# Separate fill and use counts for the two shared PSUM banks in the ScalarE stream of the pipelined attention sequence

A Trainium2 kernel in raw Bass, reviewed for correctness before it was run.

## The reference

~~~python
import numpy as np
import jax
import jax.numpy as jnp
def _softmax(x, axis=-1):
    return jax.nn.softmax(x, axis=axis)
def _gelu(x):
    return jax.nn.gelu(x, approximate=True)
def _silu(x):
    return jax.nn.silu(x)
def _sigmoid(x):
    return jax.nn.sigmoid(x)
def _layernorm(x, axis=-1, eps=1e-05):
    m = jnp.mean(x, axis=axis, keepdims=True)
    v = jnp.var(x, axis=axis, keepdims=True)
    return (x - m) / jnp.sqrt(v + eps)
def _scatter_add(tgt, idx, src, axis=0):
    return tgt.at[idx].add(src)
def _segment_sum(src, seg, n):
    return jax.ops.segment_sum(src, seg, n)
kernel_name = 'mk_macaron_d1_jaxref_r4_82ab8d'
def setup_inputs(seed: int=0):
    np.random.seed(seed)
    _w = jnp.asarray
    def _L0_attn_setup():
        import jax, jax.numpy as jnp
        import numpy as np
        B, T, C = (2, 512, 256)
        NHEADS = 16
        HEAD_DIM = C // NHEADS
        THETA = 10000.0
        SCALE_BASE = 512.0
        GN_EPS = 1e-05
        def _rotate_half(x):
            x1 = x[..., 0::2]
            x2 = x[..., 1::2]
            return jnp.stack([-x2, x1], axis=-1).reshape(x.shape)
        def _rope_xpos(q, k, T):
            d = q.shape[-1]
            half = jnp.arange(0, d, 2, dtype=jnp.float32)
            inv_freq = 1.0 / THETA ** (half / d)
            t = jnp.arange(T, dtype=jnp.float32)
            freqs = t[:, None] * inv_freq[None, :]
            freqs = jnp.repeat(freqs, 2, axis=-1)
            scale_vec = (half + 0.4 * d) / (1.4 * d)
            power = (t - T // 2) / SCALE_BASE
            scale = scale_vec[None, :] ** power[:, None]
            scale = jnp.repeat(scale, 2, axis=-1)
            cos, sin = (jnp.cos(freqs), jnp.sin(freqs))
            q = q * (cos * scale) + _rotate_half(q) * (sin * scale)
            k = k * (cos / scale) + _rotate_half(k) * (sin / scale)
            return (q, k)
        def _decay_mask(T):
            gamma = 1.0 - 2.0 ** (-5.0 - jnp.arange(NHEADS, dtype=jnp.float32))
            idx = jnp.arange(T)
            diff = idx[:, None] - idx[None, :]
            causal = diff >= 0
            expn = jnp.where(causal, diff, 0).astype(jnp.float32)
            return jnp.where(causal[None], gamma[:, None, None] ** expn[None], 0.0)
        key = jax.random.key(seed)
        ks = jax.random.split(key, 4)
        s = 0.02
        return {'x': jax.random.normal(ks[0], (B, T, C), jnp.float32), 'w_qkv': jax.random.normal(ks[1], (3 * C, C), jnp.float32) * s, 'w_gated': jax.random.normal(ks[2], (C, C), jnp.float32) * s, 'w_proj': jax.random.normal(ks[3], (C, C), jnp.float32) * s, 'gn_weight': jnp.ones((C,), jnp.float32), 'gn_bias': jnp.zeros((C,), jnp.float32)}
    _L0_attn_in = _L0_attn_setup()
    def _L0_ffn_setup():
        import jax, jax.numpy as jnp
        import numpy as np
        NUM_EXPERTS = 8
        TOP_K = 2
        CAPACITY_FACTOR = 1.0
        def _dispatch_compute(xf, top_expert, w1, w2, capacity):
            tokens, hs = xf.shape
            tpe = jnp.bincount(top_expert, length=NUM_EXPERTS)
            indices = jnp.argsort(top_expert)
            offsets = jnp.concatenate([jnp.zeros((1,), tpe.dtype), jnp.cumsum(tpe)[:-1]])
            slot = jnp.arange(capacity)
            pos = offsets[:, None] + slot[None, :]
            valid = slot[None, :] < tpe[:, None]
            tok_idx = indices[jnp.minimum(pos, tokens - 1)]
            xe = jnp.where(valid[..., None], xf[tok_idx], 0.0)
            h = jax.nn.gelu(jnp.einsum('ech,ehf->ecf', xe, w1), approximate=True)
            ye = jnp.einsum('ecf,efh->ech', h, w2)
            tok_safe = jnp.where(valid, tok_idx, tokens)
            out = jnp.zeros((tokens + 1, hs), xf.dtype).at[tok_safe.reshape(-1)].add(ye.reshape(-1, hs))
            return out[:tokens]
        key = jax.random.key(seed)
        k1, k2, k3, k4 = jax.random.split(key, 4)
        hs, ffn = (256, 1024)
        x = jax.random.normal(k1, (512, 2, hs), dtype=jnp.float32)
        router_w = jax.random.normal(k2, (hs, NUM_EXPERTS), dtype=jnp.float32) * hs ** (-0.5)
        w1 = jax.random.normal(k3, (NUM_EXPERTS, hs, ffn), dtype=jnp.float32) * 0.02
        w2 = jax.random.normal(k4, (NUM_EXPERTS, ffn, hs), dtype=jnp.float32) * 0.02
        bias = jnp.zeros((1, 1, hs), dtype=jnp.float32)
        return {'x': x, 'router_w': router_w, 'w1': w1, 'w2': w2, 'bias': bias}
    _L0_ffn_in = _L0_ffn_setup()
    _d = {'L0_attn_x': _L0_attn_in['x'], 'L0_attn_w_qkv': _L0_attn_in['w_qkv'], 'L0_attn_w_gated': _L0_attn_in['w_gated'], 'L0_attn_w_proj': _L0_attn_in['w_proj'], 'L0_attn_gn_weight': _L0_attn_in['gn_weight'], 'L0_attn_gn_bias': _L0_attn_in['gn_bias'], 'L0_ffn_router_w': _L0_ffn_in['router_w'], 'L0_ffn_w1': _L0_ffn_in['w1'], 'L0_ffn_w2': _L0_ffn_in['w2'], 'L0_ffn_bias': _L0_ffn_in['bias']}
    _x0 = _d['L0_attn_x']
    _d['L0_attn_x'] = jax.random.normal(jax.random.fold_in(jax.random.key(seed), 1), (8, 1024, 256), dtype=_x0.dtype)
    del _x0
    return _d
def reference(L0_attn_x, L0_attn_w_qkv, L0_attn_w_gated, L0_attn_w_proj, L0_attn_gn_weight, L0_attn_gn_bias, L0_ffn_router_w, L0_ffn_w1, L0_ffn_w2, L0_ffn_bias):
    def _L0_attn_ref(x, w_qkv, w_gated, w_proj, gn_weight, gn_bias):
        import jax, jax.numpy as jnp
        import numpy as np
        B, T, C = (2, 512, 256)
        NHEADS = 16
        HEAD_DIM = C // NHEADS
        THETA = 10000.0
        SCALE_BASE = 512.0
        GN_EPS = 1e-05
        def _rotate_half(x):
            x1 = x[..., 0::2]
            x2 = x[..., 1::2]
            return jnp.stack([-x2, x1], axis=-1).reshape(x.shape)
        def _rope_xpos(q, k, T):
            d = q.shape[-1]
            half = jnp.arange(0, d, 2, dtype=jnp.float32)
            inv_freq = 1.0 / THETA ** (half / d)
            t = jnp.arange(T, dtype=jnp.float32)
            freqs = t[:, None] * inv_freq[None, :]
            freqs = jnp.repeat(freqs, 2, axis=-1)
            scale_vec = (half + 0.4 * d) / (1.4 * d)
            power = (t - T // 2) / SCALE_BASE
            scale = scale_vec[None, :] ** power[:, None]
            scale = jnp.repeat(scale, 2, axis=-1)
            cos, sin = (jnp.cos(freqs), jnp.sin(freqs))
            q = q * (cos * scale) + _rotate_half(q) * (sin * scale)
            k = k * (cos / scale) + _rotate_half(k) * (sin / scale)
            return (q, k)
        def _decay_mask(T):
            gamma = 1.0 - 2.0 ** (-5.0 - jnp.arange(NHEADS, dtype=jnp.float32))
            idx = jnp.arange(T)
            diff = idx[:, None] - idx[None, :]
            causal = diff >= 0
            expn = jnp.where(causal, diff, 0).astype(jnp.float32)
            return jnp.where(causal[None], gamma[:, None, None] ** expn[None], 0.0)
        Bx, Tx, Cx = x.shape
        qkv = x @ w_qkv.T
        q, k, v = jnp.split(qkv, 3, axis=-1)
        def to_heads(u):
            return u.reshape(Bx, Tx, NHEADS, HEAD_DIM).transpose(0, 2, 1, 3)
        q, k, v = (to_heads(q), to_heads(k), to_heads(v))
        q, k = _rope_xpos(q, k, Tx)
        mask = _decay_mask(Tx)
        scores = jnp.einsum('bhtd,bhsd->bhts', q, k) * HEAD_DIM ** (-0.5)
        scores = scores * mask[None]
        y = jnp.einsum('bhts,bhsd->bhtd', scores, v)
        y = y.transpose(0, 2, 1, 3).reshape(Bx, Tx, Cx)
        yt = y.transpose(0, 2, 1).reshape(Bx, NHEADS, HEAD_DIM, Tx)
        mean = yt.mean(axis=(2, 3), keepdims=True)
        var = yt.var(axis=(2, 3), keepdims=True)
        yn = (yt - mean) / jnp.sqrt(var + GN_EPS)
        yn = yn.reshape(Bx, Cx, Tx)
        yn = yn * gn_weight[None, :, None] + gn_bias[None, :, None]
        yn = yn.transpose(0, 2, 1)
        out = jax.nn.silu(x @ w_gated.T) * yn
        return out @ w_proj.T
    def _L0_ffn_ref(x, router_w, w1, w2, bias):
        import jax, jax.numpy as jnp
        import numpy as np
        NUM_EXPERTS = 8
        TOP_K = 2
        CAPACITY_FACTOR = 1.0
        def _dispatch_compute(xf, top_expert, w1, w2, capacity):
            tokens, hs = xf.shape
            tpe = jnp.bincount(top_expert, length=NUM_EXPERTS)
            indices = jnp.argsort(top_expert)
            offsets = jnp.concatenate([jnp.zeros((1,), tpe.dtype), jnp.cumsum(tpe)[:-1]])
            slot = jnp.arange(capacity)
            pos = offsets[:, None] + slot[None, :]
            valid = slot[None, :] < tpe[:, None]
            tok_idx = indices[jnp.minimum(pos, tokens - 1)]
            xe = jnp.where(valid[..., None], xf[tok_idx], 0.0)
            h = jax.nn.gelu(jnp.einsum('ech,ehf->ecf', xe, w1), approximate=True)
            ye = jnp.einsum('ecf,efh->ech', h, w2)
            tok_safe = jnp.where(valid, tok_idx, tokens)
            out = jnp.zeros((tokens + 1, hs), xf.dtype).at[tok_safe.reshape(-1)].add(ye.reshape(-1, hs))
            return out[:tokens]
        sl, bs, hs = x.shape
        tokens = sl * bs
        capacity = int(CAPACITY_FACTOR * tokens / NUM_EXPERTS)
        xf = x.reshape(tokens, hs)
        scores = jax.nn.softmax(xf @ router_w, axis=-1)
        expert_weights, top_experts = jax.lax.top_k(scores, TOP_K)
        out = jnp.zeros_like(xf)
        for k in range(TOP_K):
            y = _dispatch_compute(xf, top_experts[:, k].astype(jnp.int32), w1, w2, capacity)
            out = out + y * expert_weights[:, k][:, None]
        return out.reshape(sl, bs, hs) + bias
    x = L0_attn_x
    x = x + 0.5 * _L0_ffn_ref(_layernorm(x, axis=-1), L0_ffn_router_w, L0_ffn_w1, L0_ffn_w2, L0_ffn_bias)
    x = x + _L0_attn_ref(_layernorm(x, axis=-1), L0_attn_w_qkv, L0_attn_w_gated, L0_attn_w_proj, L0_attn_gn_weight, L0_attn_gn_bias)
    x = x + 0.5 * _L0_ffn_ref(_layernorm(x, axis=-1), L0_ffn_router_w, L0_ffn_w1, L0_ffn_w2, L0_ffn_bias)
    return x
_drawn_inputs = setup_inputs
def setup_inputs(seed=0):
    import zlib
    import numpy as np
    out = dict(_drawn_inputs(seed))
    spreads = {'L0_attn_gn_weight': (1.0, 0.6), 'L0_attn_gn_bias': (0.0, 0.8), 'L0_ffn_bias': (0.0, 0.1)}
    factors = {}
    for name, (base, spread) in spreads.items():
        noise = np.random.default_rng([zlib.crc32(name.encode()), seed]).standard_normal(out[name].shape)
        drawn = base * np.exp(spread * noise) if base else spread * noise
        out[name] = jnp.asarray(drawn.astype(out[name].dtype))
    for name, factor in factors.items():
        out[name] = (out[name] * factor).astype(out[name].dtype)
    return out
~~~

## The kernel before

This version deadlocked:

~~~text
DeadlockException: Deadlock detected!
simulate(): machine quiescent with 6 timeline(s) still parked — deadlock:
  core 0 I-10837: parked on SemWait { wait: SyncWait { sync_type: semaphore, id: 219, ant_name: Some("attn_v"), wait_mode: sem_ge_reg, wait_value: None, wait_reg: Some("Activation_tmp_10834") }, receive_overhead_ns: 8 }
  core 0 I-10839: parked on DeviceAcquire { device: Engine { engine: Activation, component: WAIT_STAGE }, role: OTHER, parts: DeviceParts { mask: 65535, mode: 0 } }
  core 0 I-15875: parked on SemWait { wait: SyncWait { sync_type: semaphore, id: 246, ant_name: Some("attn_yg"), wait_mode: sem_ge_reg, wait_value: None, wait_reg: Some("DVE_tmp_13887") }, receive_overhead_ns: 11 }
  core 0 I-1682: parked on SemWait { wait: SyncWait { sync_type: semaphore, id: 246, ant_name: Some("attn_yg"), wait_mode: sem_ge_imm, wait_value: Some(2), wait_reg: None }, receive_overhead_ns: 8 }
  core 0 I-399: parked on SemWait { wait: SyncWait { sync_type: semaphore, id: 149, ant_name: Some("route1_xn"), wait_mode: sem_ge_reg, wait_value: None, wait_reg: Some("SP_tmp_396") }, receive_overhead_ns: 0 }
  core 0 I-6060: parked on SemWait { wait: SyncWait { sync_type: semaphore, id: 224, ant_name: Some("attn_vz"), wait_mode: sem_ge_reg, wait_value: None, wait_reg: Some("PE_tmp_5929") }, receive_overhead_ns: 12 }
  Core 0: ACT waits for PE, PE waits for ACT.
  The program has branches, so an instruction said to be still to come may never run.
[cut]
~~~

Parts that the change does not touch are left out, as marked.

~~~python
import numpy as np
import concourse.bass as bass
from concourse import mybir
from contextlib import ExitStack
DT = mybir.dt
ALU = mybir.AluOpType
ACT = mybir.ActivationFunctionType
AX = mybir.AxisListType
P = 128
B, T, C = 8, 1024, 256
N = B * T
NT = T // P
KC = C // P
H, D = 16, 16
HH = H // KC
E, TOPK, FF = 8, 2, 1024
CAP = N // E
FJ = FF // P
G = 512
GT = G // P
GE = 2 * CAP // G
NP = TOPK * E // 2
NG = NP * GE
SLOTS = NG * G
ROWS = N + G
EPS = 1e-5
BIG = 1.0e6
RT = TOPK * NT
CONST_COLS = dict(ident=P, before=P, causal=P, headmean=P, stateblk=C, pairsel=2, decay=KC,
# ... lines 30 to 38 left out
class Count:
    def __init__(self):
        self.n, self.shift = 0, 0
    def up(self, k=1):
        self.n += k
        return self.n + self.shift
# ... lines 45 to 49 left out
def macaron_kernel(nc, x_in, w_qkv, w_gated, w_proj, gn_w, gn_b, router_w, w1, w2, f_bias,
# ... lines 51 to 53 left out
    with ctx:
        def sb(name, shape, dt=fp32, mem=ctx):
            return mem.enter_context(nc.sbuf_tensor(name, shape, dt))
        def sems(prefix, names):
            return Names({n: ctx.enter_context(nc.semaphore(f"{prefix}_{n}")) for n in names.split()})
        acc1 = nc.dram_tensor("acc1", [ROWS, C], fp32).ap()
        xn_d = nc.dram_tensor("xn_rows", [ROWS, C], fp32).ap()
        slot_d = [nc.dram_tensor(f"slot_table{r}", [SLOTS, 2], fp32).ap() for r in range(2)]
        at, ncol = const_at()
        cst = sb("cst", [P, ncol])
        K_ = {n: cst[:, a:b] for n, (a, b) in at.items()}
# ... lines 65 to 70 left out
        W_QK, W_V, W_G, W_P = 0, 2 * C, 3 * C, 4 * C
# ... lines 72 to 122 left out
        bank = [ctx.enter_context(nc.psum_tensor(f"bank{i}", [P, 512], fp32)) for i in range(8)]
        S0 = sems("setup", "const vec rw zero acc_z out_z xn_z slot0 slot1 rope wraw wT wTh wTl bias memset base passed")
        RN = "x x_odd lnst lnmv lnrv lnrs lnnm xn xnst trp trp_r xT xT_r sm sm_r exp link pay scat scat1 sent stored half o"
        R = [sems(f"route{r}", RN) for r in range(2)]
        F = [sems(f"ffn{r}", "w1raw w2raw w1h w1l w2h w2l tab0 tab1 tab2 tab3 xe0 xe1 xT xh xl up gelu hh hl down y add")
             for r in range(2)]
        A = sems("attn", "x lnst lnmv lnrv lnrs lnnm xn qk qk_r v v_r t t_r roped vz qkT qm "
# ... lines 130 to 235 left out
        def _(pool):
# ... lines 237 to 255 left out
            FIRST, SECOND = range(NT), range(NT, RT)
# ... lines 257 to 264 left out
            def ffn(r):
# ... lines 266 to 278 left out
                def add(p, j, end):
                    if not end:
                        held(pool, f.y, p * GE * GT + (j + 1) * GT)
                    if not (isinstance(p, int) and p == 0 and j == 0):
                        held(pool, f.add, p * (GE * GT * 16) + j * GT * 16)
                    for t in range(GT):
# ... lines 285 to 295 left out
                def pair(p, last, late):
                    for j in range(GE):
                        add(p, j, last and j == GE - 1)
                        g3 = j + 3
                        if not (last and g3 >= GE):
                            gather(g3 % GE, [(tabs[g3 % GE], p * 16 + 16 * (g3 // GE) + 16), (f.xT, p * GE + j + 2)])
                        if late and late[j] is not None:
                            scatter(r, late[j], late[j] if r == 0 else 0, SECOND)
                if r == 0:
# ... lines 305 to 329 left out
            def sequence(b, tail, front, sent):
                for i in range(NT):
# ... lines 332 to 335 left out
                    if tail is not None:
# ... lines 337 to 344 left out
                        if OUT_AT[i][-1:] == (NT - 1,):
                            residual_power(tail)
                    if front is not None and STATS_AT[i][-1:] == (NT - 1,):
                        power(A, lnf, front)
            power(A, lnf, 0)
# ... lines 350 to 365 left out
        def _(pe):
            pe.wait_ge(S0.const, 16)
            def route_tile(r, b, t, xn, tr_free, tr_full):
                S = R[r]
# ... lines 370 to 376 left out
            def counts(r, b):
                S = R[r]
# ... lines 379 to 401 left out
            def ffn(r):
                f = F[r]
                xes = [f.xe0, f.xe1]
                def transposes(j, xe_value, xl_value):
# ... lines 406 to 411 left out
                    last.then_inc(f.xT, 1)
                def up(j, fj, up_free):
                    if up_free is not None:
                        pe.wait_ge(f.gelu, up_free)
                    n = 0
                    for k in range(KC):
                        w = slice(fj * P, (fj + 1) * P)
                        for a, c in ((w1h, xh), (w1h, xl), (w1l, xh)):
                            last = pe.matmul(bank[fj % 2][:], a[:, k, w], c[j % 2][:, k, :], start=(n == 0), stop=(n == 5))
                            n += 1
                    last.then_inc(f.up, 1)
                def down(j, fj, tiles=range(GT)):
                    for t in tiles:
                        s = slice(t * P, (t + 1) * P)
                        o = bank[2 + 2 * (j % 2) + t // 2][:, (t % 2) * C:(t % 2 + 1) * C]
                        for n, (a, c) in enumerate(((hh, w2h), (hh, w2l), (hl, w2h))):
                            last = pe.matmul(o, a[:, fj, s], c[:, fj, :], start=(fj == 0 and n == 0 and t % 2 == 0),
                                             stop=(fj == FJ - 1 and n == 2), skip_group_check=True)
                    if fj == FJ - 1:
                        last.then_inc(f.down, 1)
# ... lines 432 to 435 left out
                for fj in range(FJ):
                    up(0, fj, None if fj < 2 else fj - 1)
                def pair(p, last, first):
                    for j in range(GE - last):
                        for fj in range(FJ):
# ... lines 441 to 449 left out
                            if j % 2 == 1:
                                pe.wait_ge(f.w1l, (p * 2 + j // 2 + 1) * FJ + fj + 1)
                            up((j + 1) % GE, fj, (p * GE + j + 1) * FJ + fj - 1)
                            if fj == 5 and not (last and j + 2 >= GE):
                                jj = (j + 2) % GE
                                transposes(jj, (p * (GE // 2) + (j + 2) // 2 + 1) * GT * 16, (p * GE + j + 2) * KC)
# ... lines 456 to 473 left out
            ffn(0)
            c1, c2 = Count(), Count()
            shared, fulls, frees = (c1, c2), (A.v, A.t), (A.v_r, A.t_r)
            def front_tile(b, t):
                pe.wait_ge(A.xn, b * NT + t + 2)
                pe.wait_ge(frees[t % 2], shared[t % 2].up())
                for k in range(KC):
                    last = pe.transpose(bank[1 + t % 2][:, k * P:(k + 1) * P], xn_f[:, t % 4, k * P:(k + 1) * P], ident)
# ... lines 482 to 499 left out
            def project_values(b, i):
                pe.wait_ge(A.fl, b * NT + i + 1)
                pe.wait_ge(A.v_r, c1.up())
                split_product(bank[1][:, 0:C], *tile_parts(i), *w_parts(W_V, C)).then_inc(A.v, 1)
            def gate(half):
                s = slice(half * 512, (half + 1) * 512)
                x_parts = (lambda k: xnh[:, k, s]), (lambda k: xnl[:, k, s])
                for m in (1, 0):
                    pe.wait_ge(frees[m], shared[m].up())
                    split_product(bank[1 + m][:], *x_parts, *w_parts(W_G + m * P, P), True).then_inc(fulls[m], 1)
            def scores(b, i):
# ... lines 511 to 542 left out
            def head_means(b):
                pe.wait_ge(A.gmv, b + 1)
                pe.wait_ge(A.v_r, c1.up())
                pe.matmul(bank[1][:, 0:KC], headmean, gmv[:, :, 0], start=True, stop=True).then_inc(A.gs, 1)
            def head_variances(b):
                pe.wait_ge(A.gs_r, b + 1)
                pe.wait_ge(A.v_r, c1.up())
                pe.matmul(bank[1][:, 0:KC], headmean, gsm[:, 1, :], start=True, stop=True).then_inc(A.gs, 1)
            def out_tile(b, t, nth):
# ... lines 552 to 557 left out
            def residual_route(b, t):
                pe.wait_ge(R[1].xn, b * NT + t + 1)
                pe.wait_ge(frees[t % 2], shared[t % 2].up())
                for k in range(KC):
                    last = pe.transpose(bank[1 + t % 2][:, k * P:(k + 1) * P], xn_r[:, t, k * P:(k + 1) * P], ident)
                last.then_inc(fulls[t % 2], 1)
            def residual_logits(b):
                pe.wait_ge(R[1].xT, b * NT + NT)
                pe.wait_ge(A.v_r, c1.up())
                for t in range(NT):
                    for k in range(KC):
                        last = pe.matmul(bank[1][:, t * E:(t + 1) * E], xrT[:, t, k, :], rw[:, k, :], start=(k == 0), stop=(k == KC - 1))
                last.then_inc(R[1].sm, 1)
            def residual_counts(b):
                pe.wait_ge(R[1].link, b * LINKS + OH_LINK)
                pe.wait_ge(A.v_r, c1.up())
                flat = oh[:].rearrange("p k t e -> p (k t e)")
                pe.matmul(bank[1][:, 0:RT * E], before, flat, start=True, stop=True)
                pe.matmul(bank[1][:, RT * E:2 * RT * E], ones[:], flat, start=True, stop=True).then_inc(R[1].sm, 1)
            def turn(b, i):
                pe.wait_ge(A.roped, b * NT + i + 1)
                pe.wait_ge(A.t_r, c2.up())
                for n in range(2 * KC):
                    last = pe.transpose(bank[2][:, n * P:(n + 1) * P], qk[:, i % 2, n * P:(n + 1) * P], ident)
# ... lines 582 to 588 left out
            def sequence(b, tail, front):
                for i in range(NT):
                    if tail is not None:
                        if i == 1:
                            head_variances(tail)
                        if i == CHOICE_STEP:
                            residual_logits(tail)
                        if OUT_AT[i]:
# ... lines 597 to 609 left out
                    tiles_between(tail, front, i, 0)
                    if tail is not None and i == 0:
                        head_means(tail)
                    memory(b, i)
                    tiles_between(tail, front, i, 1)
                    attend(b, i)
                    if tail is not None and i == CHOICE_STEP:
                        residual_counts(tail)
                    tiles_between(tail, front, i, 2)
# ... lines 619 to 626 left out
            with pe.Fori(0, B - 2) as i:
                for c, uses in zip(shared, BANK_USES):
                    c.enter(i, uses)
                sequence(i + 1, i, i + 2)
            for c in shared:
                c.leave(B - 2)
            sequence(B - 1, B - 2, None)
# ... lines 634 to 640 left out
            residual_counts(B - 1)
            pe.wait_ge(A.v_r, c1.up())
            ffn(1)
        @block.scalar
        def _(act):
# ... lines 646 to 674 left out
            def ffn(r):
# ... lines 676 to 680 left out
                def gelu(j, fj, up_value, lo_value):
                    act.wait_ge(f.up, up_value)
                    if lo_value is not None:
                        act.wait_ge(f.hl, lo_value)
# ... lines 685 to 690 left out
                def weigh(p, j, end):
                    act.wait_ge(f.down, p * GE + j + 1)
                    if not (isinstance(p, int) and p == 0 and j < 2):
                        act.wait_ge(f.add, (p * GE + j - 1) * GT * 16)
                    for t in range(GT):
                        if end and t == GT // 2:
                            act.wait_ge(f.down, NG + 1)
                        act.activation(yb[j % 2][:, t, :], bank[2 + 2 * (j % 2) + t // 2][:, (t % 2) * C:(t % 2 + 1) * C],
# ... lines 699 to 707 left out
                for fj in range(FJ):
                    gelu(0, fj, fj + 1, None if fj < 2 else fj - 1)
                def pair(p, last):
                    for j in range(GE):
                        for fj in range(FJ):
                            if not (last and j == GE - 1):
                                g1 = (p * GE + j + 1) * FJ + fj
                                gelu((j + 1) % GE, fj, g1 + 1, g1 - 1)
                            if j % 2 == 0 and not (last and j == GE - 2):
                                if fj == 0:
                                    act.wait_ge(f.w1raw, (p * 2 + j // 2 + 2) * 16)
                                high1(fj)
                            if j % 2 == 1 and not (last and j == GE - 1):
                                if fj == 0:
                                    act.wait_ge(f.w2raw, (p * 2 + j // 2 + 2) * 16)
                                high2(fj)
                            if fj == 5 and not (last and j + 2 >= GE):
                                split_x((j + 2) % GE, p * GE + j + 3)
                        weigh(p, j, last and j == GE - 1)
                pair(0, False)
                with act.Fori(1, NP - 1) as p:
                    pair(p, False)
                pair(NP - 1, True)
            ffn(0)
            c1, c2 = Count(), Count()
            shared, fulls, frees = (c1, c2), (A.v, A.t), (A.v_r, A.t_r)
            act.sem_inc(A.v_r, 1)
            act.sem_inc(A.t_r, 1)
            act.sem_inc(A.y_r, 1)
            def front_norm(b, t):
                if t == 0:
                    act.wait_ge(A.lnnm, b + 1)
                if t >= 4:
                    act.wait_ge(A.f, b * NT + t - 3)
                normalise(A, lnf, xn_f[:, t % 4, :], xb, t)
            def front_evac(b, t):
                act.wait_ge(fulls[t % 2], shared[t % 2].up())
                act.activation(xnh[:, :, t * P:(t + 1) * P], bank[1 + t % 2][:, 0:C].rearrange("p (k x) -> p k x", k=KC), ACT.Copy)\
                    .then_inc(A.f, 1)
            def values(b, i):
                act.wait_ge(A.v, c1.up())
                dst = vz[:, i % 2, :].rearrange("p (m a y) -> p m a y", a=4, y=D)[:, :, 0:4:3, :]
                act.activation(dst, bank[1][:, 0:C].rearrange("p (m a y) -> p m a y", a=2, y=D), ACT.Copy).then_inc(A.vz, 1)
                act.wait_ge(A.vz, b * NT + i + 1)
                act.sem_inc(A.v_r, 1)
            def gate(b, half, tail):
                if half == 0 and tail is not None:
                    act.wait_ge(A.gated, tail * KC + KC)
                for n, m in enumerate((1, 0)):
                    act.wait_ge(fulls[m], shared[m].up())
                    act.activation(gT[:, m, half * 512:(half + 1) * 512], bank[1 + m][:], ACT.Silu).then_inc(A.g, 1)
                    act.wait_ge(A.g, b * 4 + half * KC + n + 1)
                    act.sem_inc(frees[m], 1)
            def head_norm(b):
                act.wait_ge(A.gaff, b + 1)
                act.wait_ge(A.moved, b + 1)
                for k in range(KC):
                    act.activation(yg[:, k, :], yT[:, k, :], ACT.Identity, bias=gsm[:, 6, k:k + 1], scale=gsm[:, 4, k:k + 1])\
                        .then_inc(A.yg, 1)
            def queries(b, i):
                act.wait_ge(A.t, c2.up())
                full = bank[2][:].rearrange("p (n x) -> p n x", x=P)
                act.activation(qkT[:, i % 2, :, :], full, ACT.Copy).then_inc(A.qkT, 1)
                for par in range(2):
                    last = act.activation(qm[:, i % 2, :, par, :], full[:, 0:KC, :], ACT.Copy, scale=K_["pairsel"][:, par:par + 1])
                last.then_inc(A.qm, 1)
                act.wait_ge(A.qkT, b * NT + i + 1)
                act.wait_ge(A.qm, b * NT + i + 1)
                act.sem_inc(A.t_r, 1)
            def output(b, i, tail=None):
                act.wait_ge(A.y, b * NT + i + 1)
                if i == 0 and tail is not None:
                    act.wait_ge(A.moved, tail + 1)
                dst = yT[:, :, i * P:(i + 1) * P] if i else y0[:]
                act.activation(dst, bank[5][:, 0:C].rearrange("p (k x) -> p k x", k=KC), ACT.Copy)\
                    .then_inc(A.y_r, 1)
            def gated_high(b):
                for k in range(KC):
                    act.wait_ge(A.gated, b * KC + k + 1)
                    act.activation(ygh[:, k, :], yg[:, k, :], ACT.Copy).then_inc(A.ygh, 1)
            def residual_norm(b, t):
                if t == 0:
                    act.wait_ge(R[1].lnnm, b + 1)
                normalise(R[1], lnr, xn_r[:, t, :], xr, t)
            def residual_evac(b, t):
                act.wait_ge(fulls[t % 2], shared[t % 2].up())
                act.activation(xrT[:, t, :, :], bank[1 + t % 2][:, 0:KC * P].rearrange("p (k x) -> p k x", k=KC), ACT.Copy)\
                    .then_inc(R[1].xT, 1)
                act.wait_ge(R[1].xT, b * NT + t + 1)
                act.sem_inc(frees[t % 2], 1)
            def small_use():
                c1.up()
            def sequence(b, tail, front):
                for i in range(NT):
                    if i:
                        output(b, i - 1, tail)
                    elif tail is not None:
                        output(tail, NT - 1)
                    if tail is not None and i in (1, CHOICE_STEP):
                        small_use()
                    if i + 1 < NT or front is not None:
                        queries(b, i + 1)
                        values(b, i + 1)
                    if tail is not None and i == 1:
                        head_norm(tail)
                    if i in GATE_AT:
                        gate(b, GATE_AT.index(i), tail)
                    if tail is not None:
                        for t in NORM_AT[i]:
                            residual_norm(tail, t)
                        if i == GATING_STEP + 1:
                            gated_high(tail)
                        if i == CHOICE_STEP:
                            exponents(R[1], tail)
                    if front is not None:
                        for t in FRONT_AT[i]:
                            front_norm(front, t)
                    for n in range(3):
                        for kind, t in fillers(tail, front, i, n):
                            if kind == "route":
                                residual_evac(tail, t)
                            else:
                                front_evac(front, t)
                        if tail is not None and (i, n) in ((0, 0), (CHOICE_STEP, 1)):
                            small_use()
            for t in range(NT + 2):
                if t < NT:
                    front_norm(0, t)
                if t >= 2:
                    front_evac(0, t - 2)
            values(0, 0)
            queries(0, 0)
            sequence(0, None, 1)
            with act.Fori(0, B - 2) as i:
                for c, uses in zip(shared, BANK_USES):
                    c.enter(i, uses)
                sequence(i + 1, i, i + 2)
            for c in shared:
                c.leave(B - 2)
            sequence(B - 1, B - 2, None)
            output(B - 1, NT - 1)
            small_use()
            small_use()
            head_norm(B - 1)
            gated_high(B - 1)
            for t in range(NT + 1):
                if t < NT:
                    residual_norm(B - 1, t)
                if t >= 1:
                    residual_evac(B - 1, t - 1)
            exponents(R[1], B - 1)
            ffn(1)
        @block.vector
        def _(dve):
            def tile_stats(S, ln, x, t):
                dve.bn_stats(ln.st[:, t, :], x[:, t, :]).then_inc(S.lnst, 1)
            def norm_stats(S, ln, b):
                dve.wait_ge(S.lnst, b * NT + NT)
                mean, sq = (lambda a: ln.st[:, :, 3 * a + 1]), (lambda a: ln.st[:, :, 3 * a + 2])
                dve.tensor_tensor(ln.mv[:, 0], mean(0), mean(1), ALU.add).then_inc(S.lnmv, 1)
                dve.tensor_tensor(ln.mv[:, 1], mean(0), mean(1), ALU.subtract).then_inc(S.lnmv, 1)
                dve.tensor_tensor(ln.mv[:, 2], sq(0), sq(1), ALU.add).then_inc(S.lnmv, 1)
                dve.wait_ge(S.lnmv, b * LN_STEPS + 2)
                dve.tensor_tensor(ln.mv[:, 3], ln.mv[:, 1], ln.mv[:, 1], ALU.mult).then_inc(S.lnmv, 1)
                dve.wait_ge(S.lnmv, b * LN_STEPS + 4)
                dve.scalar_tensor_tensor(ln.mv[:, 4], ln.mv[:, 3], C / 4.0, ln.mv[:, 2], ALU.mult, ALU.add).then_inc(S.lnmv, 1)
                dve.wait_ge(S.lnmv, b * LN_STEPS + LN_STEPS)
                dve.tensor_scalar(ln.rv[:], ln.mv[:, 4], 1.0 / C, EPS, ALU.mult, ALU.add).then_inc(S.lnrv, 1)
            def norm_shift(S, ln, b):
                dve.wait_ge(S.lnrs, b + 1)
                dve.scalar_tensor_tensor(ln.nm[:], ln.mv[:, 0], -0.5, ln.rs[:], ALU.mult, ALU.mult).then_inc(S.lnnm, 1)
            te = [P, NT, E]
            over_t = lambda a: a.unsqueeze(1).to_broadcast(te)
            over_e = lambda a: a.unsqueeze(2).to_broadcast(te)
            def steps(S, b, before):
                n = [before]
                def did(ins):
                    ins.then_inc(S.link, 1)
                    n[0] += 1
                def after(step):
                    assert step <= n[0]
                    dve.wait_ge(S.link, b * LINKS + step)
                return did, after, n
            def choices(r, b):
                read_logits(r, b)
                S = R[r]
                did, after, n = steps(S, b, 1)
                did(dve.tensor_scalar(dl[:], dl[:], -87.0, None, ALU.max))
                assert n[0] == EXP_LINK
                after(2)
                did(dve.scalar_tensor_tensor(key[:, 0], dl[:], 0.0, over_t(K_["revexp"]), ALU.is_ge, ALU.mult))
                after(3)
                did(dve.tensor_reduce(sel[:, 0, 0:NT], key[:, 0], AX.X, ALU.max))
                after(4)
                did(dve.tensor_tensor(oh[:, 0], key[:, 0], over_e(sel[:, 0, 0:NT]), ALU.is_equal))
                after(5)
                did(dve.scalar_tensor_tensor(d2[:], oh[:, 0], -1.0e30, dl[:], ALU.mult, ALU.add))
                after(6)
                did(dve.tensor_reduce(red[:, 1, :], d2[:], AX.X, ALU.max))
                after(7)
                did(dve.tensor_tensor(key[:, 1], d2[:], over_e(red[:, 1, :]), ALU.is_equal))
                after(8)
                did(dve.tensor_tensor(key[:, 1], key[:, 1], over_t(K_["revexp"]), ALU.mult))
                after(9)
                did(dve.tensor_reduce(sel[:, 0, NT:RT], key[:, 1], AX.X, ALU.max))
                after(10)
                did(dve.tensor_tensor(oh[:, 1], key[:, 1], over_e(sel[:, 0, NT:RT]), ALU.is_equal))
                assert n[0] == OH_LINK
            def read_logits(r, b):
                S = R[r]
                did, after, n = steps(S, b, 0)
                logit = bank[SMALL_BANK[r]][:, 0:NT * E].rearrange("p (t e) -> p t e", e=E)
                dve.wait_ge(S.sm, b * 2 + 1)
                did(dve.tensor_reduce(red[:, 0, :], logit, AX.X, ALU.max))
                after(1)
                dve.tensor_tensor(dl[:], logit, over_e(red[:, 0, :]), ALU.subtract).then_inc(S.sm_r, 1)
                dve.wait_ge(S.sm_r, b * 2 + 2)
                if r == 1:
                    dve.sem_inc(A.v_r, 1)
            def places(r, b):
                S = R[r]
                did, after, n = steps(S, b, OH_LINK)
                dve.wait_ge(S.exp, b + 1)
                did(dve.tensor_reduce(red[:, 2, :], ex[:], AX.X, ALU.add))
                after(OH_LINK)
                did(dve.tensor_tensor(key[:], oh[:], ex[:].unsqueeze(1).to_broadcast([P, TOPK, NT, E]), ALU.mult))
                dve.wait_ge(S.sm, b * 2 + 2)
                ahead = bank[SMALL_BANK[r]][:, 0:RT * E].rearrange("p (k t e) -> p k t e", k=TOPK, t=NT)
                whole = bank[SMALL_BANK[r]][:, RT * E:2 * RT * E].rearrange("p (k t e) -> p k t e", k=TOPK, t=NT)
                flat = lambda a: a.rearrange("p k e t -> p (k e t)")
                by_t = lambda a: a.rearrange("p k e t -> p k t e")
                did(dve.tensor_copy(by_t(cnt[:]), whole))
                after(OH_LINK + 1)
# ... lines 941 to 961 left out
            def entries(r, b, q):
                S = R[r]
# ... lines 964 to 1026 left out
            def ffn(r):
# ... lines 1028 to 1054 left out
                def pair(p, last):
                    for j in range(GE):
                        for fj in range(FJ):
                            go = not (last and j == GE - 1)
                            value = (p * GE + j + 1) * FJ + fj + 1
                            if go:
                                high(fj, value)
                            if j % 2 == 0 and not (last and j == GE - 2):
                                low1(fj, (p * 2 + j // 2 + 1) * FJ + fj + 1)
                            if j % 2 == 1 and not (last and j == GE - 1):
                                low2(fj, (p * 2 + j // 2 + 1) * FJ + fj + 1)
                            if go:
                                low(fj, value)
                            if fj == 5 and not (last and j + 2 >= GE):
                                split_x((j + 2) % GE, (p * GE + j + 2) * KC + 1)
                pair(0, False)
# ... lines 1071 to 1176 left out
            def sequence(b, tail, front):
# ... lines 1178 to 1180 left out
                for i in range(NT):
                    if tail is not None:
                        if i == 0:
                            channel_stats(tail, NT - 1)
                            channels(tail)
                        if i == 1:
                            head_variance(tail)
                        if i == CHOICE_STEP:
                            choices(1, tail)
                    if front is not None and FRONT_AT[i][:1] == (0,):
                        norm_shift(A, lnf, front)
                    if tail is not None:
                        for n, t in enumerate(OUT_AT[i]):
                            residual(tail, t, n)
                    for r in range(4):
                        mask(b, i, r)
                    carry(b, i)
                    if i + 2 < NT or front is not None:
                        rotate(b, i + 2)
                    if tail is not None:
                        if i == 1:
                            affine(tail)
                        if NORM_AT[i][:1] == (0,):
                            norm_shift(R[1], lnr, tail)
                        for t in OUT_AT[i]:
                            residual_stats(tail, t)
                        if OUT_AT[i][-1:] == (NT - 1,):
                            norm_stats(R[1], lnr, tail)
                    for n in range(3):
                        for kind, t in fillers(tail, front, i, n):
                            if kind == "front":
                                front_low(front, t)
                    if tail is not None:
                        if i == 0:
                            about_head(tail)
                        if i == GATING_STEP:
                            gating(tail)
                        if i == GATING_STEP + 1:
                            gated_low(tail)
                        if i == CHOICE_STEP:
                            places(1, tail)
                        if i == CHOICE_STEP + 1:
                            residual_entries(tail)
                    if front is not None:
                        front_stats(front, STATS_AT[i])
                    if i:
                        channel_stats(b, i - 1)
            start_route(1)
            front_stats(0, range(NT))
            norm_shift(A, lnf, 0)
            for t in range(NT):
                front_low(0, t)
            dve.wait_ge(S0.rope, NT * 16)
            rotate(0, 0)
            rotate(0, 1)
            sequence(0, None, 1)
            with dve.Fori(0, B - 2) as i:
                sequence(i + 1, i, i + 2)
            sequence(B - 1, B - 2, None)
            channel_stats(B - 1, NT - 1)
            channels(B - 1)
            about_head(B - 1)
            head_variance(B - 1)
            affine(B - 1)
            gating(B - 1)
            gated_low(B - 1)
            for t in range(NT):
                residual(B - 1, t, t)
                residual_stats(B - 1, t)
            norm_stats(R[1], lnr, B - 1)
            norm_shift(R[1], lnr, B - 1)
            choices(1, B - 1)
            places(1, B - 1)
            residual_entries(B - 1)
            ffn(1)
SCORE_BANKS = (3, 4, 6, 7)
SMALL_BANK = (7, 1)
GATE_AT = (2, 4)
GATING_STEP = 1
OUT_AT = ((), (), (), tuple(range(NT)), (), (), (), ())
NORM_AT = ((), (), (), (), (0, 1, 2, 3, 4, 5), (6, 7), (), ())
ROUTE_AT = ((), (), (), (), (0, 1, 2, 3), (4, 5, 6, 7), (), ())
BIAS_AT = ((), (), (), (), (), (0, 1, 2, 3), (4, 5, 6, 7), ())
CHOICE_STEP = 6
SENT_AT = ((), (0, 1, 2), (3, 4, 5), (6, 7, 8), (9, 10, 11), (12, 13, 14, 15), (), ())
STATS_AT = ((0, 1, 2, 3), (), (4, 5, 6, 7), (), (), (), (), ())
FRONT_AT = ((), (), (), (), (), (0,), (1, 2, 3, 4), (5, 6, 7))
def fillers(tail, front, i, n):
    tiles = [("route", t) for t in ROUTE_AT[i] if tail is not None]
    tiles += [("front", t) for t in FRONT_AT[i] if front is not None]
    return (tiles[0:2], tiles[2:3], tiles[3:])[n]
SMALL_USES = 4
BANK_USES = (NT + 2 + NT // 2 + NT // 2 + SMALL_USES, NT + 2 + NT // 2 + NT // 2)
EXP_LINK, OH_LINK, PLACE_LINK, LINKS = 2, 11, 23, 30
GLINKS = 9
LN_STEPS = 5
def shape_constants():
    p = np.arange(P)
    h = np.arange(H, dtype=np.float32)
    gamma = (np.float32(1.0) - np.float32(2.0) ** (np.float32(-5.0) - h)).astype(np.float64)
    at, n = const_at()
    c = np.zeros((P, n), np.float32)
    def put(name, a):
        c[:, at[name][0]:at[name][1]] = a
    head = p // D
    put("ident", np.eye(P))
    put("before", p[:, None] < p[None, :])
    put("causal", p[:, None] <= p[None, :])
    same = head[:, None] == head[None, :]
    put("headmean", same / D)
    decay = np.stack([gamma[k * HH + head] ** P for k in range(KC)], 1)
    put("stateblk", np.concatenate([same * decay[:, k:k + 1] for k in range(KC)], 1))
    put("pairsel", head[:, None] % 2 == np.arange(2)[None, :])
    put("decay", decay)
    put("revexp", (E - np.arange(E))[None, :])
    put("restart", (np.arange(RT * E) % NT != 0)[None, :])
    put("slotbase", (E * CAP + np.arange(RT) // NT * (E * CAP))[None, :])
    put("mhalf", -0.5)
    put("ids", np.arange(NT)[None, :] * P + p[:, None])
    half = np.arange(0, D, 2, dtype=np.float32)
    inv = (np.float32(1.0) / np.float32(10000.0) ** (half / np.float32(D))).astype(np.float32)
    t = np.arange(T, dtype=np.float32)
    ang = (t[:, None] * inv[None, :]).astype(np.float32).astype(np.float64)
    vec = ((half + np.float32(0.4 * D)) / np.float32(1.4 * D)).astype(np.float64)
    scale = vec[None, :] ** ((t.astype(np.float64) - T // 2) / 512.0)[:, None]
    tau = (np.arange(T) % P).astype(np.float64)
    rope = np.zeros((T, 2, 2, H, D))
    for w, s, g in ((0, scale * D ** -0.5, tau), (1, 1.0 / scale, -tau)):
        dec = gamma[None, :] ** g[:, None]
        for half_ in range(2):
            rope[:, 0, w, :, half_::2] = (np.cos(ang) * s)[:, None, :] * dec[:, :, None]
            rope[:, 1, w, :, half_::2] = (np.sin(ang) * s * (-1.0 if half_ == 0 else 1.0))[:, None, :] * dec[:, :, None]
    rope = rope.reshape(NT, P, 2, 2 * C).astype(np.float32)
    slots = np.zeros((SLOTS, 2), np.uint32)
    slots[:, 0] = N + np.arange(SLOTS) % G
    return c, rope, slots.view(np.float32)
_INS = ["L0_attn_x", "L0_attn_w_qkv", "L0_attn_w_gated", "L0_attn_w_proj", "L0_attn_gn_weight", "L0_attn_gn_bias",
        "L0_ffn_router_w", "L0_ffn_w1", "L0_ffn_w2", "L0_ffn_bias"]
def kernel(**inputs):
    import concourse.bacc as bacc
    from concourse.bass_utils import run_bass_kernel_spmd
    nc = bacc.Bacc("TRN2", target_bir_lowering=False, num_devices=1)
    arrays = {name: np.ascontiguousarray(inputs[name]) for name in _INS}
    arrays["L0_attn_x"] = arrays["L0_attn_x"].reshape(N, C)
    arrays["consts"], arrays["rope"], arrays["slots"] = shape_constants()
    args = [nc.dram_tensor(f"in_{n}", a.shape, mybir.dt.from_np(a.dtype), kind="ExternalInput").ap() for n, a in arrays.items()]
    out = nc.dram_tensor("out_rows", (ROWS, C), DT.float32, kind="ExternalOutput").ap()
    macaron_kernel(nc, *args, out)
    r = run_bass_kernel_spmd(nc, [{f"in_{n}": a for n, a in arrays.items()}], core_ids=[0])
    return r.results[0]["out_rows"][0:N].reshape(B, T, C)
~~~

## The change

Banks 1 and 2 are shared by several kinds of work, each with a "full" semaphore (`A.v`, `A.t`) and a "free" semaphore (`A.v_r`, `A.t_r`). Four small matmuls per batch borrow bank 1 and signal `A.gs` or `R[1].sm` instead of `A.v`. The change therefore stops ScalarE from counting them and steps its loop counters by `BANK_FILLS`. TensorE keeps counting every occupation with `BANK_USES`. This should remove the deadlock in which ScalarE waited for `A.v` values that were never produced.

~~~diff
--- before.py
+++ after.py
@@ -794,18 +794,14 @@
                 act.activation(xrT[:, t, :, :], bank[1 + t % 2][:, 0:KC * P].rearrange("p (k x) -> p k x", k=KC), ACT.Copy)\
                     .then_inc(R[1].xT, 1)
                 act.wait_ge(R[1].xT, b * NT + t + 1)
                 act.sem_inc(frees[t % 2], 1)
-            def small_use():
-                c1.up()
             def sequence(b, tail, front):
                 for i in range(NT):
                     if i:
                         output(b, i - 1, tail)
                     elif tail is not None:
                         output(tail, NT - 1)
-                    if tail is not None and i in (1, CHOICE_STEP):
-                        small_use()
                     if i + 1 < NT or front is not None:
                         queries(b, i + 1)
                         values(b, i + 1)
                     if tail is not None and i == 1:
@@ -827,10 +823,8 @@
                             if kind == "route":
                                 residual_evac(tail, t)
                             else:
                                 front_evac(front, t)
-                        if tail is not None and (i, n) in ((0, 0), (CHOICE_STEP, 1)):
-                            small_use()
             for t in range(NT + 2):
                 if t < NT:
                     front_norm(0, t)
                 if t >= 2:
@@ -838,17 +832,15 @@
             values(0, 0)
             queries(0, 0)
             sequence(0, None, 1)
             with act.Fori(0, B - 2) as i:
-                for c, uses in zip(shared, BANK_USES):
+                for c, uses in zip(shared, BANK_FILLS):
                     c.enter(i, uses)
                 sequence(i + 1, i, i + 2)
             for c in shared:
                 c.leave(B - 2)
             sequence(B - 1, B - 2, None)
             output(B - 1, NT - 1)
-            small_use()
-            small_use()
             head_norm(B - 1)
             gated_high(B - 1)
             for t in range(NT + 1):
                 if t < NT:
@@ -1269,9 +1261,10 @@
     tiles = [("route", t) for t in ROUTE_AT[i] if tail is not None]
     tiles += [("front", t) for t in FRONT_AT[i] if front is not None]
     return (tiles[0:2], tiles[2:3], tiles[3:])[n]
 SMALL_USES = 4
-BANK_USES = (NT + 2 + NT // 2 + NT // 2 + SMALL_USES, NT + 2 + NT // 2 + NT // 2)
+BANK_FILLS = (NT + 2 + NT // 2 + NT // 2,) * 2
+BANK_USES = (BANK_FILLS[0] + SMALL_USES, BANK_FILLS[1])
 EXP_LINK, OH_LINK, PLACE_LINK, LINKS = 2, 11, 23, 30
 GLINKS = 9
 LN_STEPS = 5
 def shape_constants():
~~~

## The check

The check is the build for the chip, then a run in the instruction-level simulator with its race detector on. The run must end, and the outputs must be finite and agree with the reference within bounds. The ways it can end:

A. it passes
B. a data race: two accesses to the same memory (SBUF, PSUM or DRAM) that nothing orders, a PSUM bank conflict among them
C. a semaphore race: a wait that different increments can meet, or an increment or clear that is not ordered with a wait and can change what the wait sees
D. deadlock or hang: instructions wait on each other for ever, whether the build finds the cycle, the simulator stops, or the run times out
E. NaN or inf turns up in an output or on the way
F. wrong values: finite, but they differ from the reference by more than the check allows
G. a read of memory that was never written or still holds another tile's data, or an access out of bounds
H. the build refuses the kernel: no space, an operand or instruction that the hardware rules do not allow, or a check of the builder such as low-precision accumulation
I. the chip stops the program with an error

## The review, before the run

**Fill counts on ScalarE.** `A.v` is raised by `project_values`, by `gate` with m = 0, and by even-numbered route and front tiles. `head_means` and `head_variances` end in `.then_inc(A.gs, 1)`; `residual_logits` and `residual_counts` end in an increment of `R[1].sm`. So ScalarE must skip those four.
- One loop trip gives bank 1 8 values + 2 gates + 4 routes + 4 fronts = 18 fills. Bank 2 gets 8 turns + 2 + 4 + 4 = 18. `BANK_FILLS` is 18 for both.
- Before the loop ScalarE counts 4 + 1 + 8 + 2 + 4 = 19 on bank 1, none of them small uses. The first loop wait, `values(1, 1)`, is therefore for 20.
- The old stop is explained. Two uncounted fills were added before `values(1, 2)`, so `A.yg` never rose and VectorE and another engine waited on it.

**Use counts on TensorE.** `BANK_USES` stays (22, 18), and every use calls `c1.up()`, `c2.up()` or `shared[...].up()`. `enter` and `leave` are not shown, but the step matches the uses.

**Semaphore race on `A.v_r`.** ScalarE and VectorE both raise it, but use k+1 starts only after release k, so the increments form a chain. `A.v` is raised by TensorE alone. Safe.

**`vz` double buffer.** `values(b, i+1)` waits for the fill by `project_values(b, i+1)`. That should follow the reads of step i-1 in TensorE order. Safe.

**`xn_f` four slots.** `front_norm` for t >= 4 waits `A.f` at `b * NT + t - 3`, which means the old tile has already been transposed and evacuated. Safe.

**Fill order against evacuation order.** Gates go m = 1 then 0 on both engines, and both take tiles through `fillers`. Safe.

**Small uses against VectorE order.** Each small use of bank 1 is freed by VectorE, so VectorE must reach the release without needing a later bank-1 fill.
- `head_means`, step 0: the release belongs in `about_head`. No filler tile exists in step 0. Safe.
- `head_variances`, step 1: VectorE runs `head_variance(tail)` at the start of the step. Safe.
- `residual_logits`, step 6: `choices(1, tail)` is first in VectorE's step and does `dve.sem_inc(A.v_r, 1)`. Safe.
- `residual_counts`, step 6: this one does not close.

`FRONT_AT[6]` is (1, 2, 3, 4) and `ROUTE_AT[6]` is empty. `fillers` therefore gives f1, f2 for n = 0, f3 for n = 1 and f4 for n = 2. Tile 4 is even and goes to `bank[1 + t % 2]`, bank 1.

TensorE runs `attend`, then `residual_counts(tail)`, then `tiles_between(tail, front, i, 2)`. So f4 waits on `A.v_r` until the counts are read out of bank 1. Their reader is `places(1, tail)` on VectorE, which waits `S.sm` and copies `whole`.

VectorE's step 6 first runs `for n in range(3)` over all fillers, including `front_low(front, 4)`, and only then `places(1, tail)`. The body of `front_low` is hidden. However, `front_evac` raises only `A.f` and never frees the bank, so `front_low` must read the filled bank and free it.

The cycle is:
- VectorE in `front_low(front, 4)` waits for ScalarE's `front_evac(front, 4)`.
- ScalarE waits on `A.v` for TensorE's f4.
- TensorE waits on `A.v_r` for VectorE's `places`, which is behind `front_low`.

It is reached in the first loop trip (b = 1, tail 0, front 2). `sequence(0, None, 1)` has no tail, so it escapes. The old version stopped around step 1 of that trip and could not show it. Running `places` before the n = 2 fillers on VectorE, or f4 before the counts on TensorE, would break the cycle.

**Shapes, dtypes, numerics.** The change touches no access pattern, dtype or arithmetic.

**Least trusted place.** The order of `residual_counts`, front tile 4 and `places` at `CHOICE_STEP`.

Chances: A 6%, B 2%, C 2%, D 86%, E 0.5%, F 2%, G 0.5%, H 0.5%, I 0.5%.

Forecast: D

## The result

The version failed with a data race.

~~~text
RaceCondition: Single-core race (core 0)
WRITE(yT) without proper synchronization with prior op READ(yT) which is Activation instruction #950, but this WRITE is only synchronized with Activation instructions through #949.
Prior Instruction I-10836 : ACT Activation wait:S[attn_moved]>=R[Activation_tmp_10801] out=[dt.float32@yg_set:[[2048, 128], [1, 1024]]] in=[dt.float32@yT_set:[[2048, 128], [1, 1024]], dt.float32@gsm_set+12:[[16, 128], [1, 1]], dt.float32@gsm_set+8:[[16, 128], [1, 1]], 0] func=ActivationFunctionType.Identity  update:S[attn_yg]++1
Current Instruction I-10839 : ACT Activation wait:S[attn_y]>=R[Activation_tmp_10805] out=[dt.float32@yT_set+128:[[2048, 128], [1024, 2], [1, 128]]] in=[dt.float32@bank5_set:[[512, 128], [1, 256]], 0, 1, 0] func=ActivationFunctionType.Copy  update:S[attn_y_r]++1
~~~

## The repair

A later version passed the same check. Against the failing version:

~~~diff
--- before.py
+++ after.py
@@ -607,21 +607,21 @@
                         project(b, i + 2)
                     if i in GATE_AT:
                         gate(GATE_AT.index(i))
                     tiles_between(tail, front, i, 0)
                     if tail is not None and i == 0:
                         head_means(tail)
                     memory(b, i)
                     tiles_between(tail, front, i, 1)
                     attend(b, i)
+                    tiles_between(tail, front, i, 2)
                     if tail is not None and i == CHOICE_STEP:
                         residual_counts(tail)
-                    tiles_between(tail, front, i, 2)
             pe.wait_ge(F[0].y, NG * GT)
             for t in range(NT):
                 front_tile(0, t)
             project(0, 0)
             project_values(0, 0)
             project(0, 1)
             turn(0, 0)
             sequence(0, None, 1)
             with pe.Fori(0, B - 2) as i:
@@ -772,18 +772,20 @@
                     last = act.activation(qm[:, i % 2, :, par, :], full[:, 0:KC, :], ACT.Copy, scale=K_["pairsel"][:, par:par + 1])
                 last.then_inc(A.qm, 1)
                 act.wait_ge(A.qkT, b * NT + i + 1)
                 act.wait_ge(A.qm, b * NT + i + 1)
                 act.sem_inc(A.t_r, 1)
             def output(b, i, tail=None):
                 act.wait_ge(A.y, b * NT + i + 1)
                 if i == 0 and tail is not None:
                     act.wait_ge(A.moved, tail + 1)
+                if i == 1 and tail is not None:
+                    act.wait_ge(A.yg, tail * KC + KC)
                 dst = yT[:, :, i * P:(i + 1) * P] if i else y0[:]
                 act.activation(dst, bank[5][:, 0:C].rearrange("p (k x) -> p k x", k=KC), ACT.Copy)\
                     .then_inc(A.y_r, 1)
             def gated_high(b):
                 for k in range(KC):
                     act.wait_ge(A.gated, b * KC + k + 1)
                     act.activation(ygh[:, k, :], yg[:, k, :], ACT.Copy).then_inc(A.ygh, 1)
             def residual_norm(b, t):
                 if t == 0:
~~~

## Which parts matter

Each of these was run through the same check:

- only the part of the repair at lines 616 to 618 (from `if tail is not None and i == CHOICE_STEP:`) of the failing version: failed with a data race, as before
- only the part of the repair at lines 781 to 781 (from `dst = yT[:, :, i * P:(i + 1) * P] if i else y0[:]`) of the failing version: deadlocked ("DeadlockException: Deadlock detected! / simulate(): machine quiescent with 46 timeline(s) still parked — deadlock: /   core 0 I-11064: parked on SemWait { wait: SyncWait { sync_type: semaphore, id: 219, ant_name: Some("attn_v"), wait_mode: sem_ge_reg, wait_value: None, wait_reg: Some("Activation_tmp_11061") }, receive_overhead_ns: 8 }")

## Why

**The two instructions.** I-10836 reads `yT_set` from offset 0 over 1024 columns, with bias `gsm_set+12` and scale `gsm_set+8`. With KC = 2 those are `gsm[:, 6, 0]` and `gsm[:, 4, 0]`, so it is the k = 0 activation of `head_norm(tail)`.

I-10839 writes `yT_set+128`, 128 columns in each of two halves. That is `dst = yT[:, :, i * P:(i + 1) * P] if i else y0[:]` with i = 1, so it is `output(b, 1, tail)`. Both waits compare against a register, which places them in the `act.Fori` body.

**The order on ScalarE.** In step 1, `sequence` runs `output(b, 0, tail)`, which goes to the side buffer `y0`. Then come `queries(b, 2)`, `values(b, 2)` and `head_norm(tail)`. `NORM_AT[1]` and `FRONT_AT[1]` are empty, and `fillers` yields nothing.

The next work is step 2's `output(b, i - 1, tail)` with i = 2. It overwrites columns 128 to 255 of `yT`, which still holds batch `tail`, directly behind the activations that read it.

**Why nothing orders them.** `output` waits for `A.y`. Only at `i == 0` does it also wait for `A.moved`, and that protects `y0`. Neither wait covers the completion of `head_norm`, whose only signal is `A.yg`.

Program order on ScalarE does not count as synchronisation for the detector between these two activations: it says the write is ordered only through #949, one short of the read. A likely source of that bound is the self-wait `act.wait_ge(A.vz, b * NT + i + 1)` in `values`, just before `head_norm`. The message does not name it.

**The change exposed the race.** The diff edits neither `output` nor `head_norm`. The first `head_norm` call lies in the first loop trip, since `sequence(0, None, 1)` has no tail. In the earlier version the extra `small_use()` counts stopped ScalarE on `A.v` ahead of it, consistent with the engines then parked on `attn_yg`. With the fill counts corrected, ScalarE goes on into the race.

**What the repair does.** The line `act.wait_ge(A.yg, tail * KC + KC)` at `i == 1` removes the race. `head_norm` raises `A.yg` twice per batch, so the wait is met when both reads of that tail are complete. It cannot block on itself, because `head_norm(tail)` comes earlier in ScalarE's code. Later tiles follow that wait, so one wait is enough. This is a real ordering, not a silenced check.

**The other hunk is a second fault.** Moving `tiles_between(tail, front, i, 2)` ahead of `residual_counts(tail)` does nothing for the race: alone, it failed as before. With only the wait added, the kernel deadlocked with ScalarE parked on `attn_v`. Both hunks are therefore needed.

A reading of that deadlock from the code, at step 6:
- TensorE places `residual_counts` before front tile 4. Both use bank 1, so tile 4 waits for `A.v_r`.
- VectorE places `front_low(front, 4)` before `places(1, tail)`, which reads the counts.
- ScalarE's `front_evac(front, 4)` waits for `A.v` from tile 4.

If `front_low` waits for that evacuation and `places` frees bank 1, the cycle closes. Both bodies are at least partly left out, and the printed part of the message shows one parked instruction, so the exact holder is not proved. The hunk that reverses this order is the one that was missing when it deadlocked.

**Not settled.** The message does not say which trip raced. It also does not say whether the k = 1 read would be reported.

## On a chip

Harm on a chip looks unlikely, but nothing shown proves it either way. The Trainium skill's "ScalarE: Activation LUTs" page gives about 93 ns of overlap between back-to-back activations, the time of about 112 of 1024 columns at 0.833 ns each, while the write goes to columns 128 to 255. No page measures a write after a read on ScalarE or promises that such an order holds.

## The review in hindsight

The review found a real fault, but not the first one. Its step 6 cycle is supported: with only the `A.yg` wait added, the kernel deadlocked on `attn_v`, and the repair makes the very reordering it suggested, "f4 before the counts on TensorE". The race lies at step 2, earlier in ScalarE's code than step 6.

The remark "The old version stopped around step 1 of that trip and could not show it." was right, but it was applied only to the deadlock. The review had also written that "`A.yg` never rose", which says `head_norm` had never run. Everything from there to step 6 was new ground, and its buffers needed the same check.

`yT` and `y0` do not appear in the review, and B got 2%. The printed ScalarE code was enough to raise the suspicion, though the TensorE code behind `A.y` is partly left out: `head_norm(tail)` reads all of `yT[:, k, :]` in step 1, and the next call, `output(b, 1, tail)`, writes `yT`. Its only waits are `A.y` and, at `i == 0`, `A.moved`. The self-wait on `A.vz` in `values` shows that the kernel does wait on its own engine's completions elsewhere.

## What to carry to other kernels

When a change lifts a deadlock, list the instructions that could not run before, in code order from the old stopping point, and check each buffer they read or overwrite. The fault reached first decides what the run reports, so a real deadlock further on can be hidden by a race ahead of it; go on checking past the first fault, since each one has to be mended. On ScalarE, program order is not enough for the race detector: where one instruction reads a buffer and a later one writes it, look for a wait that covers the reader's completion, or an explicit drain. A side buffer for the first tile, such as `y0`, does not protect the second tile.
